# A change to a kernel

A Trainium2 kernel in raw Bass. Each change is traced through the code before it is run; then its result is given, and at the end why.

## The inputs

From the reference program:

~~~python
kernel_name = 'mk_flamingo_gated_d4_seqx_r8_1d4021'
~~~

The reference program's inputs, by name, type and shape:

~~~text
x: float32 [8, 256, 128]
ctx_1024: float32 [8, 256, 128]
mask_BxS2_if0: int32 [8, 256]
g_xattn: float32 [4]
g_ffn: float32 [4]
L0_ffn_ew: float32 [6, 3]
L0_ffn_act_w: float32 [6]
L0_ffn_We: float32 [20, 128, 128]
L0_ffn_be: float32 [20, 128]
L0_ffn_Wq: float32 [6, 128, 128]
L0_ffn_Wk: float32 [6, 128, 128]
L0_ffn_Wv: float32 [6, 128, 128]
L0_ffn_Wo: float32 [6, 128, 128]
L0_ffn_ln_g: float32 [128]
L0_ffn_ln_b: float32 [128]
L1_xattn_ln_gamma: float32 [128]
L1_xattn_ln_beta: float32 [128]
L1_xattn_w_q: float32 [128, 1024]
L1_xattn_w_kv: float32 [128, 2048]
L1_xattn_w_out: float32 [1024, 128]
L1_xattn_b_out: float32 [128]
L1_xattn_gate: float32 [1]
L1_ffn_clip_x: float32 [1]
L1_ffn_clip_down: float32 [1]
L1_ffn_w_gate: float32 [352, 128]
L1_ffn_w_up: float32 [352, 128]
L1_ffn_w_down: float32 [128, 352]
L2_xattn_W: float32 [128, 128]
L2_xattn_b: float32 [128]
L2_ffn_w1: float32 [512, 128]
L2_ffn_b1: float32 [512]
L2_ffn_w2: float32 [128, 512]
L2_ffn_b2: float32 [128]
L3_xattn_Wq: float32 [128, 128]
L3_xattn_bq: float32 [128]
L3_xattn_Wk: float32 [128, 128]
L3_xattn_bk: float32 [128]
L3_xattn_Wv: float32 [128, 128]
L3_xattn_bv: float32 [128]
L3_xattn_Wo: float32 [128, 128]
L3_xattn_bo: float32 [128]
L3_ffn_r1_w: float32 [64, 134]
L3_ffn_r1_b: float32 [64]
L3_ffn_r2_w: float32 [32, 64]
L3_ffn_w_up: float32 [32, 512, 128]
L3_ffn_w_down: float32 [32, 128, 256]
L3_ffn_a_up: float32 [16, 256, 128]
L3_ffn_a_down: float32 [16, 128, 128]
~~~

## The kernel

This version passes the check below. Parts that the changes do not touch are left out, as marked.

~~~python
from contextlib import ExitStack
import numpy as np
import concourse.bass as bass
from concourse import mybir
from concourse.alu_op_type import AluOpType as ALU
F32 = mybir.dt.float32
BF16 = mybir.dt.bfloat16
F32R = mybir.dt.float32r
U32 = mybir.dt.uint32
I32 = mybir.dt.int32
ACT = mybir.ActivationFunctionType
AX = mybir.AxisListType.X
RMAX = bass.bass_isa.ReduceOp.max
ds = bass.ds
P = 128
B, S, D = 8, 256, 128
NT = B * S // P
MASKED = -1.0e30
ROUND = 12582912.0
SLOT, PAD, TOP = 64, 3, 63
WARM = 10
class Flow:
# ... lines 23 to 28 left out
        self.step = SLOT // dh
        self.pairs, self.outs = self.H // 2, self.H // 8
        self.copies = 6 + padded
        self.ring = 4 if node else 3
        self.turns = (5, 6, 7) if node else (5,)
        self.scale = float(dh) ** -0.5
    def own(self, sem):
        n = self.name
        self.parts_in, self.kept = sem(n + "_parts_in"), sem(n + "_kept")
        self.stk_full, self.stk_hi, self.stk_done = sem(n + "_stk_full"), sem(n + "_stk_hi"), sem(n + "_stk_done")
        self.nmax_full, self.nmax_out = sem(n + "_nmax_full"), sem(n + "_nmax_out")
        self.top_in = [sem(n + "_top_in_first"), sem(n + "_top_in_second")]
        self.slots_in = [sem(f"{n}_slots_in_{k}") for k in range(self.ring)]
# ... lines 42 to 54 left out
    def first(self, j):
# ... lines 56 to 106 left out
def flamingo(nc, T, out):
    with ExitStack() as ctx:
        def sb(name, shape, dt=F32, scope=ctx):
            return scope.enter_context(nc.sbuf_tensor(name, shape, dt))
        sems = {}
        def sem(name):
            if name not in sems:
                sems[name] = ctx.enter_context(nc.semaphore(name))
            return sems[name]
        banks = ctx.enter_context(nc.psum_tensor("bank", [P, 8, 512], F32))
        bank = [banks[:, i, :] for i in range(8)]
        bank16 = [b.bitcast(BF16) for b in bank]
        ident = sb("ident", [P, P])
# ... lines 120 to 122 left out
        bmean = sb("bmean", [P, P])
        ones = sb("ones", [P, P])
        gates = sb("gates", [P, 8])
        X = sb("X", [P, NT, D])
        Qf = sb("Qf", [P, NT, D])
        Kf = sb("Kf", [P, NT, D])
        V = sb("V", [P, NT * 16 * 32])
        OT = sb("OT", [P, 2, S])
        O = sb("O", [P, NT, D])
# ... lines 132 to 149 left out
        rope = sb("rope", [P, 2, 2, 4], scope=s0)
# ... lines 151 to 160 left out
        L3.QK, L3.Z, L3.Mf, L3.NMrow, L3.rowk, L3.order = L2.QK, L2.Z, L2.Mf, L2.NMrow, L2.rowk, L2.order
        s4.close()
        stage_done = sem("stage_done")
        dma_in = sem("dma_in")
        dma_out = sem("dma_out")
        full = {"A": sem("full_act"), "D": sem("full_dve")}
        evac = {"A": sem("evac_act"), "D": sem("evac_dve")}
        ln_ask, ln_answer = sem("ln_ask"), sem("ln_answer")
        dve_chain, act_chain, pool_chain = sem("dve_chain"), sem("act_chain"), sem("pool_chain")
        sm_full, max_done = sem("sm_full"), sem("max_done")
        for L in attentions:
            L.own(sem)
        st_full, exp_done, pv_done, norm_done = sem("st_full"), sem("exp_done"), sem("pv_done"), sem("norm_done")
        ot_free, rt_full = sem("ot_free"), sem("rt_full")
        mean_ask, mean_full = sem("mean_ask"), sem("mean_full")
        class Seat:
# ... lines 177 to 183 left out
            def count(self, name, k=1):
                self.n[name] = self.n.get(name, 0) + k
                return self.n[name]
            def link(self, ins):
                self.links += 1
                ins.then_inc(self.chain, 1)
                self.eng.wait_ge(self.chain, self.links)
            def barrier(self):
                self.barriers += 1
                self.eng.drain().then_inc(stage_done, 1)
                self.eng.wait_ge(stage_done, 5 * self.barriers)
            def settle(self):
                for who in "AD":
                    if self.emptied[who]:
                        self.eng.wait_ge(evac[who], self.emptied[who])
            def follow(self):
                for who in "AD":
                    past = [c for w, c in self.uses[:-3] if w == who]
                    if past:
                        self.eng.wait_ge(evac[who], past[-1])
# ... lines 204 to 220 left out
        def rstd_dve(v, var, n, eps, scale):
# ... lines 222 to 225 left out
            d.wait_ge(ln_answer, v.count("ln"))
# ... lines 227 to 232 left out
        def rstd_act(a, n):
            a.eng.wait_ge(ln_ask, a.count("ln"))
# ... lines 235 to 254 left out
        t_full, t_done, u_full, u_done = sem("t_full"), sem("t_done"), sem("u_full"), sem("u_done")
        y_full, y_done = sem("y_full"), sem("y_done")
        wd_in, w_full, w_hi, w_done = sem("wd_in"), sem("w_full"), sem("w_hi"), sem("w_done")
# ... lines 258 to 268 left out
        def flow_sp(s, L, base, rows_out=None):
            e = s.eng
            for kind, u, j in L.events():
# ... lines 272 to 277 left out
                elif kind == "D":
# ... lines 279 to 284 left out
                    rows = slice(SLOT * j, SLOT * (j + 1))
                    for f, pick in enumerate((slice(1, 3), slice(1, 4, 2), slice(0, 3, 2))):
                        e.dma_start(L.QK[SLOT * j + f:SLOT * (j + 1):L.step, u % L.ring].bitcast(F32),
                                    L.Z[rows, u % 2, pick, :].bitcast(F32)).then_inc(L.slots_in[u % L.ring], 16)
        def flow_pool(g, L, base):
            e = g.eng
            for kind, u, j in L.events():
                if kind == "C":
                    if u >= 2:
                        e.wait_ge(L.stk_full, u - 1)
                    for k, src in enumerate((Qf, Kf)):
                        for t in range(2):
                            e.tensor_copy(L.permuted(L.order[:, u % 2, k, t, :], out=True),
                                          L.permuted(src[:, 2 * u + t, :])).then_inc(L.parts_in, 1)
# ... lines 299 to 309 left out
                elif kind == "S" and L.node:
# ... lines 311 to 315 left out
                    for k in range(2):
# ... lines 317 to 320 left out
                        e.tensor_tensor(lo, node, hi.bitcast(F32), ALU.subtract).then_inc(L.parts_in, 1)
        def flow_pe(p, L, base):
# ... lines 323 to 346 left out
            def mask_a(g):
                if g > Pb + 1:
                    pe.wait_ge(max_done, g - 1)
                for t in range(2):
                    o = t * S + t * P
                    for x in range(2):
                        pe.matmul(bank[L.first(g - Pb) + x][:, o:o + P], identb[:, :], cmask[:, 0, :], start=(t == 0), stop=False,
                                  skip_group_check=True)
            for kind, u, j in L.events():
# ... lines 356 to 358 left out
                if kind == "W":
                    b = turning(kind, u, j)
                    pe.wait_ge(wd_in, 2 * u + 2)
                    for k in range(3):
                        e_ = NODES[u][k][0]
                        w = wd[:, k, :] if k < 2 else Wn[:, 2, u, :]
                        pe.matmul(b[:, k * P:(k + 1) * P], WeT[:, e_, :], w, start=True, stop=True,
                                  skip_group_check=True)
                        last = pe.matmul(b[:, 3 * P + k:3 * P + k + 1], w, beT[:, e_:e_ + 1], start=True, stop=True,
                                         skip_group_check=True)
# ... lines 369 to 478 left out
        def flow_act(a, L, base):
# ... lines 480 to 482 left out
            for kind, u, j in L.events():
# ... lines 484 to 492 left out
                elif kind == "O":
                    act.wait_ge(pv_done, (Pb + L.pairs * u) // 2 + 2 * (j + 1))
                    act.copy(OT[:].rearrange("p k q -> p (k q)"), bank[4]).then_inc(ot_free, 1)
# ... lines 496 to 529 left out
        def flow_dve(v, L, base):
# ... lines 531 to 533 left out
            for kind, u, j in L.events():
# ... lines 535 to 577 left out
                elif kind == "W":
                    b = bank[place[kind, u, j]]
                    par = u % 2
# ... lines 581 to 592 left out
        def setup_sp(s):
            e = s.eng
            e.dma_start(X[:], x_rows).then_inc(dma_in, 16)
            e.dma_start(ident[:], T["c_ident"]).then_inc(dma_in, 16)
            e.dma_start(cmaskf[:], T["c_mask"].rearrange("a p k -> p a k")).then_inc(dma_in, 16)
            e.dma_start(bmean[:], T["c_bmean"]).then_inc(dma_in, 16)
            e.dma_start(gates[:, 0:4], T["g_xattn"].rearrange("(a n) -> a n", a=1).to_broadcast([P, 4])).then_inc(dma_in, 16)
            e.dma_start(gates[:, 4:8], T["g_ffn"].rearrange("(a n) -> a n", a=1).to_broadcast([P, 4])).then_inc(dma_in, 16)
# ... lines 601 to 606 left out
        def setup_dve(v):
            v.eng.wait_ge(dma_in, 16 * v.count("in", N_IN))
# ... lines 609 to 611 left out
        def setup_act(a):
            a.eng.wait_ge(dma_in, 16 * a.count("in", N_IN))
            a.eng.activation(gates[:], gates[:], ACT.Tanh)
            a.barrier()
        def loaded(seat, n):
            seat.eng.wait_ge(dma_in, 16 * seat.count("in", n))
        def rotate(seat, src, dst, tmp):
            e = seat.eng
            for j in range(2):
# ... lines 621 to 623 left out
                xe, xo, ye, yo = part(src, 0), part(src, 1), part(dst, 0), part(dst, 1)
# ... lines 625 to 634 left out
        def l0x_sp(s):
# ... lines 636 to 638 left out
            e.dma_start(rope[:], T["c_rope"]).then_inc(dma_in, 16)
            e.dma_start(L0.rowk[:], T["c_rows"]).then_inc(dma_in, 16)
            s.count("in", 4)
            s.barrier()
            def rows_out(b):
                e.wait_ge(norm_done, 2 * L0.outs * (b + 1))
                for j in range(2):
                    e.dma_start(T["s_heads"][b, :, j * P:(j + 1) * P, :].rearrange("h r d -> r h d"),
                                O[:, 2 * b + j, :].rearrange("p (h d) -> p h d", d=8)).then_inc(dma_out, 16)
            flow_sp(s, L0, bases[0], rows_out)
            e.wait_ge(dma_out, 16 * s.count("out", 2 * B))
# ... lines 650 to 664 left out
        def l0x_dve(v):
# ... lines 666 to 671 left out
            d.tensor_reduce(st1[:], xs, AX, ALU.add).then_inc(mean_ask, 1)
# ... lines 673 to 675 left out
            d.tensor_reduce(st1[:], sq, AX, ALU.add).then_inc(mean_ask, 1)
# ... lines 677 to 687 left out
        def l0x_pe(p):
            p.count("in", 4)
            for k in range(2):
                p.eng.wait_ge(mean_ask, k + 1)
                p.eng.matmul(bank[k][:, 0:256], bmean[:], st1[:], start=True, stop=True).then_inc(mean_full, 1)
# ... lines 693 to 704 left out
        def transposes_pe(p, src, who="ADAD"):
            for c, w in enumerate(who):
                p.follow()
                b = p.fill(w)
                for k in range(4):
                    last = p.eng.transpose(bank[b][:, k * P:(k + 1) * P], src(4 * c + k), ident[:, :])
                last.then_inc(full[w], 1)
        def cols_pe(p, weight, srcT, who="ADAD"):
# ... lines 713 to 717 left out
        def rows_pe(p, srcT, weight, who="ADAD"):
# ... lines 719 to 726 left out
        def empty(seat, me, put, who="ADAD"):
            for c, w in enumerate(who):
                b = seat.take(w, me)
                if b is not None:
                    put(c, bank[b][:, :]).then_inc(evac[me], 1)
# ... lines 732 to 734 left out
                return seat.eng.copy(o, b) if me == "A" else seat.eng.tensor_copy(o, b)
# ... lines 736 to 747 left out
                return seat.eng.copy(o, i) if me == "A" else seat.eng.tensor_copy(o, i)
# ... lines 749 to 771 left out
        for c in range(6):
            nsrc = min(c + 1, 5)
            src = c - nsrc
# ... lines 775 to 778 left out
        def l0f_sp(s):
# ... lines 780 to 791 left out
            for dst, src in loads:
                e.dma_start(dst, src).then_inc(dma_in, 16)
# ... lines 794 to 878 left out
        p_full, hi_done, lo_done = sem("p_full"), sem("hi_done"), sem("lo_done")
        vch_full, vch_free = sem("vch_full"), sem("vch_free")
        nm_in, nm_full, nm_free = sem("nm_in"), sem("nm_full"), sem("nm_free")
        l1_sm, l1_max, l1_st, l1_exp, l1_pv = sem("l1_sm"), sem("l1_max"), sem("l1_st"), sem("l1_exp"), sem("l1_pv")
        pair_done, key_sum = sem("pair_done"), sem("key_sum")
        eo_full, eo_copy, et_full, eo_free = sem("eo_full"), sem("eo_copy"), sem("et_full"), sem("eo_free")
# ... lines 885 to 912 left out
        def l1x_sp(s):
            e = s.eng
            for dst, src in ((w_q[:], T["L1_xattn_w_q"]), (w_kv[:], T["L1_xattn_w_kv"]),
# ... lines 916 to 920 left out
                e.dma_start(dst, src).then_inc(dma_in, 16)
# ... lines 922 to 924 left out
        def l1x_pool(g):
            e = g.eng
            def eye(c):
                return bc(ident[:, c:c + 8].unsqueeze(2), [P, 8, P])
# ... lines 929 to 934 left out
            for kind, u, j in order1():
                if kind == "B":
# ... lines 937 to 940 left out
                    e.tensor_tensor(Psum[:, q % 2], Pp[:, q % 4, :, 0:S], Pp[:, q % 4, :, S:2 * S],
                                    ALU.add).then_inc(key_sum, 1)
            g.barrier()
        def l1x_pe(p):
# ... lines 945 to 949 left out
            for kind, u, j in order1():
                g = 4 * u + j
                b, r = u // 2, u % 2
                if kind == "P":
# ... lines 954 to 958 left out
                    pe.matmul(bank[5][:, S:2 * S], w_kv[:, w], ctxA[:, b * S:(b + 1) * S],
                              start=True, stop=True, skip_group_check=True).then_inc(p_full, 1)
# ... lines 961 to 1005 left out
                elif kind == "W":
# ... lines 1007 to 1012 left out
                    for k in range(2):
                        for x in range(2):
                            pe.matmul(y[64 * x:64 * x + 64, 0:S], Vr[:, u % 8, k, 2 * j + x, :],
                                      Pp[:, g % 4, x, k * S:(k + 1) * S], start=(k == 0), stop=(k == 1),
                                      skip_group_check=True)
# ... lines 1018 to 1037 left out
        def l1x_act(a):
# ... lines 1039 to 1045 left out
            for kind, u, j in order1():
                g = 4 * u + j
                if kind == "P":
                    act.wait_ge(p_full, g + 1)
                    act.copy(qk_hi[:, u % 2, j, :], bank[5]).then_inc(hi_done, 1)
                elif kind == "V":
                    act.wait_ge(vch_full, 2 * u + j + 1)
                    act.copy(Vr[:, u % 8, j].rearrange("p h d -> p (h d)"), bank[6]).then_inc(vch_free, 1)
                elif kind == "B":
# ... lines 1055 to 1057 left out
                    act.activation(Pp[:, g % 4], banks[:, 2:4, :], ACT.Exp,
                                   scale=float(DH1) ** -0.5).then_inc(l1_exp, 1)
                elif kind == "E":
                    act.wait_ge(eo_full, u + 1)
                    act.copy(outT[:], bank[6][:, 0:S]).then_inc(eo_copy, 1)
            a.barrier()
        def l1x_dve(v):
# ... lines 1065 to 1073 left out
            for kind, u, j in order1():
# ... lines 1075 to 1077 left out
                if kind == "P":
                    d.wait_ge(hi_done, g + 1)
                    d.tensor_tensor(qk_lo[:, r, j, :], bank[5], qk_hi[:, r, j, :].bitcast(F32),
                                    ALU.subtract).then_inc(lo_done, 1)
                elif kind == "A":
# ... lines 1083 to 1086 left out
                    if j == 3:
# ... lines 1088 to 1093 left out
                        for x in range(2):
                            d.scalar_tensor_tensor(out=NMr[:, :, x, 8:16], in0=m, scalar=-1.0, in1=NMr[:, :, x, 0:8],
                                                   op0=ALU.mult, op1=ALU.subtract).then_inc(nm_in, 1)
# ... lines 1097 to 1107 left out
                elif kind == "T":
                    d.wait_ge(et_full, u + 1)
                    x = X[:, 2 * u:2 * u + 2, :]
                    d.scalar_tensor_tensor(out=x, in0=bank[6][:, S:2 * S].rearrange("p (t c) -> p t c", t=2),
                                           scalar=g1[:, 0:1], in1=x, op0=ALU.mult, op1=ALU.add).then_inc(eo_free, 1)
# ... lines 1113 to 1145 left out
        all_ask, all_done = sem("all_ask"), sem("all_done")
        def ffn_sp(s, Q, lay):
            e = s.eng
            for dst, src in lay:
                e.dma_start(dst, src).then_inc(dma_in, 16)
# ... lines 1151 to 1162 left out
        def ffn_pool(g, Q):
# ... lines 1164 to 1166 left out
            for k in range(2):
                g.eng.wait_ge(all_ask, g.count("all"))
# ... lines 1169 to 1184 left out
        def everywhere(v, k):
            v.eng.drain().then_inc(all_ask, 1)
            v.eng.wait_ge(all_done, v.count("all"))
# ... lines 1188 to 1274 left out
            cp = seat.eng.copy if me == "A" else seat.eng.tensor_copy
# ... lines 1276 to 1285 left out
        def ffn_pe(p, Q):
# ... lines 1287 to 1315 left out
            for i in range(1 if Q.gated else 2):
                last = pe.matmul(b[:, i * P:(i + 1) * P], ones[:, :], diag[:, i], start=True, stop=True,
                                 skip_group_check=True)
            if Q.gated:
                last = pe.matmul(b[:, P:2 * P], ones[:, :], diag[:, 0], start=True, stop=True,
                                 skip_group_check=True)
# ... lines 1322 to 1367 left out
        def x_sp(s, k):
            for dst, src in x_loads(k):
                s.eng.dma_start(dst, src).then_inc(dma_in, 16)
# ... lines 1371 to 1417 left out
        ln_ready, v_blank = sem("ln_ready"), sem("v_blank")
        def x_dve(v, k):
# ... lines 1420 to 1447 left out
            empty(v, "D", put_plain(v, "D", ocol))
            def onto_x(c, b):
                x = X[:, 4 * c:4 * c + 4, :]
                return d.scalar_tensor_tensor(out=x, in0=b.rearrange("p (t c) -> p t c", t=4), scalar=g, in1=x,
                                              op0=ALU.mult, op1=ALU.add)
            empty(v, "D", onto_x, who="DDDD")
            v.barrier()
        E, G, CAP, HID = 32, 16, 80, 64
        assert CAP == int(1.25 * B * S / E)
        NTOK = B * S
        s5 = ExitStack()
        st = sb("st", [P, NT, 8], scope=s5)
        stT = sb("stT", [8, NTOK], scope=s5)
        xfT = sb("xfT", [P, NTOK], scope=s5)
        hr = Pt[0:HID, 0:4, :].rearrange("p i c -> p (i c)")
        r1 = sb("r1", [P, HID], scope=s5)
# ... lines 1464 to 1546 stand in the diff
            loaded(p, 6)
            p.barrier()
            transposes_pe(p, lambda t: Qf[:, t, :])
            for c, w in enumerate("ADAD"):
                b = bank[p.fill(w)]
                for k in range(4):
                    last = pe.transpose(b[0:7, k * P:(k + 1) * P], st[:, 4 * c + k, 0:7], ident[:, :])
                last.then_inc(full[w], 1)
            p.settle()
            for c in range(4):
                b = bank[p.fill("A")]
                o = slice(c * 512, (c + 1) * 512)
                pe.matmul(b[0:HID, :], r1[:, :], xfT[:, o], start=True, stop=False)
# ... lines 1560 to 1562 left out
            for t in range(NT):
                last = pe.matmul(b[:, t * E:(t + 1) * E], hr[:, t * P:(t + 1) * P], r2[:, :], start=True,
                                 stop=True, skip_group_check=True)
            last.then_inc(full["D"], 1)
            p.barrier()
            for c, w in enumerate("ADAD"):
                b = bank[p.fill(w)]
                for k in range(4):
                    last = pe.transpose(b[0:E, k * P:(k + 1) * P], hit[:, 0, 4 * c + k, :], ident[:, :])
                last.then_inc(full[w], 1)
            p.barrier()
            b = bank[p.fill("D")]
            for k in range(2):
                last = pe.transpose(b[0:CAP, k * E:(k + 1) * E], vals[:, k, :], ident[0:E, 0:E])
# ... lines 1577 to 1636 stand in the diff
            rstd_act(a, NT)
            act.wait_ge(ln_ask, a.count("ln"))
            act.activation(col[:, 0:2], col[:, 2:4], ACT.Sqrt).then_inc(ln_answer, 1)
            loaded(a, 6)
            a.barrier()
            empty(a, "A", put_plain(a, "A", xfT))
            for c, w in enumerate("ADAD"):
                b = a.take(w, "A")
                if b is not None:
                    act.copy(stT[0:7, c * 512:(c + 1) * 512], bank[b][0:7, :]).then_inc(evac["A"], 1)
# ... lines 1647 to 1649 left out
            a.take("D", "A")
            act.wait_ge(ln_ask, a.count("ln"))
            act.activation(pr[:], pr[:], ACT.Exp).then_inc(ln_answer, 1)
            a.barrier()
            for c, w in enumerate("ADAD"):
                b = a.take(w, "A")
                if b is not None:
                    act.copy(sc[:, 0, c * 512:(c + 1) * 512], bank[b][0:E, :]).then_inc(evac["A"], 1)
# ... lines 1658 to 1681 stand in the diff
            ln_dve(v, X[:], Qf[:], O[:], 1e-5)
            sh = [P, NT, D]
            mean, dev = st[:, :, 0:1], col[:, 2, :]
            v.link(d.memset(st[:], 1.0))
            v.link(d.tensor_reduce(st[:, :, 0], Qf[:], AX, ALU.add))
            v.link(d.tensor_scalar(st[:, :, 0], st[:, :, 0], 1.0 / D, None, ALU.mult))
            v.link(d.tensor_tensor(O[:], Qf[:], bc(mean, sh), ALU.subtract))
            v.link(d.tensor_tensor(O[:], O[:], O[:], ALU.mult))
            v.link(d.tensor_reduce(col[:, 2], O[:], AX, ALU.add))
            v.link(d.tensor_scalar(col[:, 2], col[:, 2], 1.0 / (D - 1), None, ALU.mult))
            v.link(d.tensor_tensor(O[:], Qf[:], Qf[:], ALU.mult))
            v.link(d.tensor_reduce(col[:, 3], O[:], AX, ALU.add))
# ... lines 1694 to 1696 left out
            v.link(d.tensor_scalar(O[:], Qf[:], 1e-6, None, ALU.is_lt))
            v.link(d.scalar_tensor_tensor(out=O[:], in0=Qf[:], scalar=-1e-6, in1=O[:], op0=ALU.is_gt, op1=ALU.mult))
            v.link(d.tensor_reduce(st[:, :, 5], O[:], AX, ALU.add))
            v.link(d.tensor_scalar(st[:, :, 5], st[:, :, 5], 1.0 / D, None, ALU.mult))
            d.wait_ge(ln_answer, v.count("ln"))
# ... lines 1702 to 1715 left out
                    d.tensor_copy(stT[0:7, c * 512:(c + 1) * 512], bank[b][0:7, :]).then_inc(evac["D"], 1)
# ... lines 1717 to 1723 left out
            d.tensor_tensor(pr[:], lg, bc(m.unsqueeze(2), she), ALU.subtract).then_inc(evac["D"], 1)
            v.settle()
            d.drain().then_inc(ln_ask, 1)
            d.wait_ge(ln_answer, v.count("ln"))
            v.link(d.tensor_reduce(m, pr[:], AX, ALU.add))
            v.link(d.reciprocal(m, m))
            v.link(d.tensor_tensor(pr[:], pr[:], bc(m.unsqueeze(2), she), ALU.mult))
# ... lines 1731 to 1736 left out
            v.link(d.tensor_copy(i2[:], i8[:, :, 0:2].rearrange("p t a -> p a t")))
            for k in range(2):
                last = d.tensor_tensor(hit[:, k], bc(iotaE[:].unsqueeze(1), she),
                                       bc(i2[:, k].unsqueeze(2), she), ALU.is_equal)
            v.link(last)
            v.link(d.tensor_tensor(hit[:, 0], hit[:, 0], hit[:, 1], ALU.add))
            v.link(d.tensor_tensor(pr[:], pr[:], hit[:, 0], ALU.mult))
            v.link(d.scalar_tensor_tensor(out=hit[:, 0], in0=hit[:, 0], scalar=-1.0, in1=pr[:],
# ... lines 1745 to 1750 stand in the diff
                b = v.take(w, "D")
                if b is not None:
                    d.tensor_copy(sc[:, 0, c * 512:(c + 1) * 512], bank[b][0:E, :]).then_inc(evac["D"], 1)
            v.settle()
            for k in range(CAP // 8):
                o = slice(8 * k, 8 * k + 8)
                a_, b_ = sc[:, k % 2, :], sc[:, 1 - k % 2, :]
                v.link(d.max(vals[:, 0, o], a_))
                v.link(d.max_index(idx[:, o], vals[:, 0, o], a_))
                if k < CAP // 8 - 1:
                    v.link(d.match_replace(b_, vals[:, 0, o], a_, -3.0e38))
            v.link(d.tensor_scalar(vals[:, 0], vals[:, 0], 0.0, None, ALU.max))
            v.link(d.tensor_copy(vals[:, 1], idx[:]))
            v.barrier()
# ... lines 1765 to 1828 stand in the diff
            s = Seat(sp)
            setup_sp(s)
            l0x_sp(s)
            l0f_sp(s)
            l0f_end(s)
            l1x_sp(s)
            ffn_sp(s, QUANTS[0], ffn_loads(QUANTS[0]))
            x_sp(s, 2)
# ... lines 1837 to 1891 left out
            x_act(a, 3)
            moe_act(a)
def constants():
    r = np.arange(P)
    above = r[:, None] < r[None, :]
    mask = np.stack([np.where(above, MASKED, 0.0), np.where(above.T, MASKED, 0.0)]).astype(np.float32)
    bmean = np.where(r[:, None] // 16 == r[None, :] // 16, 1.0 / D, 0.0).astype(np.float32)
    div = np.array([10000.0 ** (i / 8) for i in range(0, 8, 2)], np.float32)
# ... lines 1900 to 1906 stand in the diff
    from concourse import mybir as _mybir
    from concourse.bass_utils import run_bass_kernel_spmd as _run
    nc = _bacc.Bacc("TRN2", target_bir_lowering=False, num_devices=1)
    laid = {k: _np.ascontiguousarray(v) for k, v in inputs.items()}
    def by_head(a):
        a = a.reshape(B, 16, 2, P, 8).transpose(3, 0, 2, 1, 4)
        return _np.ascontiguousarray(a).reshape(P, NT, D)
    laid["x_heads"] = by_head(laid["x"])
    laid["ctx_heads"] = by_head(laid["ctx_1024"])
    laid["ctxT"] = _np.ascontiguousarray(laid["ctx_1024"].reshape(-1, D).T)
    laid["L0_WeT"] = _np.ascontiguousarray(laid["L0_ffn_We"].transpose(2, 0, 1))
    laid["beT"] = _np.ascontiguousarray(laid["L0_ffn_be"].T)
    laid["L2_b1"] = _np.ascontiguousarray(laid["L2_ffn_b1"].reshape(4, P).T)
    laid["L2_WT"] = _np.ascontiguousarray(laid["L2_xattn_W"].T)
    for n in "qkvo":
# ... lines 1922 to 1939 stand in the diff
    return r.results[0]["x_out"]
~~~

## The check

Each version is built for the chip and then run in the instruction-level simulator with its race detector on. The run must end, and the outputs must be finite and agree with the reference within bounds. A version can fail by a data race, a semaphore race, a deadlock, NaN or inf, wrong values, a read of memory that it has not written, or a refusal by the build. The simulator fills memory that was never written with NaN and refuses most reads of bytes that still belong to an earlier tile. The race detector takes semaphore waits and drains, with what follows from them, as order. Queue order serves between TensorE's matmuls and transposes, except in the row-tile case below; on another engine it does not order a compute instruction's write after an earlier compute instruction's read, whatever the distance. It also counts as data races, when nothing orders them, two engines on one PSUM bank and 32-partition quadrant, reads included; two matmuls from different row tiles of one tiling mode into one bank and quadrant; and two Pool instructions in which different Q7 cores both read or both write the same 16 partitions, the cores being counted from each operand's start partition. A wait on an engine's compute instruction covers its earlier compute instructions. Most reads of SBUF or PSUM bytes last written under another tensor's name are refused, padding included.

## Change 1, to the kernel above

~~~diff
--- before.py
+++ after.py
@@ -1464,83 +1464,102 @@
         r1s = sb("r1s", [8, HID], scope=s5)
         r2 = sb("r2", [HID, E], scope=s5)
         iotaE = sb("iotaE", [P, E], scope=s5)
-        iotaT = V[:, 0:NTOK]
         pr = sb("pr", [P, NT, E], scope=s5)
         hit = sb("hit", [P, 2, NT, E], scope=s5)
         t8 = sb("t8", [P, NT, 8], scope=s5)
         i8 = sb("i8", [P, NT, 8], U32, scope=s5)
         i2 = sb("i2", [P, 2, NT], scope=s5)
         col = sb("col", [P, 4, NT], scope=s5)
-        XG = sb("XG", [P, NT, D + 1], scope=s5)
+        XG = sb("XG", [P, NT, D + 2], scope=s5)
         vals = sb("vals", [E, 2, CAP], scope=s5)
         idx = sb("idx", [E, CAP], U32, scope=s5)
         slot = sb("slot", [CAP, 2, E], scope=s5)
         sloti = sb("sloti", [CAP, E], U32, scope=s5)
-        xg = sb("xg", [CAP, 4, D + 1], scope=s5)
+        xg = sb("xg", [CAP, 4, D + 2], scope=s5)
         xeT = sb("xeT", [P, 2, CAP], scope=s5)
-        Wup = sb("Wup", [P, 2, 2, 512], scope=s5)
-        Wdn = sb("Wdn", [P, 2, 2, 2, D], scope=s5)
-        Aup = sb("Aup", [P, 2, 256], scope=s5)
-        Adn = sb("Adn", [P, 2, D], scope=s5)
         sil = sb("sil", [P, 2, 3, CAP], scope=s5)
         he = sb("he", [P, 2, 3, CAP], scope=s5)
-        wsl = sb("wsl", [CAP, 2], scope=s5)
-        ye = sb("ye", [CAP, 2, D], scope=s5)
-        yb = sb("yb", [CAP, 2, 2, D], F32R, scope=s5)
+        ye = sb("ye", [CAP, 4, D], scope=s5)
+        dsti = sb("dsti", [CAP, 4], U32, scope=s5)
+        rowS = sb("rowS", [CAP, E], scope=s5)
+        live = sb("live", [CAP, E], scope=s5)
+        dump = sb("dump", [CAP, 1], scope=s5)
+        NW, WV = 9, 4
+        Wg = sb("Wg", [P, NW - WV, 1920], scope=s5)
         with ExitStack() as s6:
             sc = sb("sc", [E, 2, NTOK], scope=s6)
-        sel = sb("sel", [CAP, 2, NTOK], F32R, scope=s5)
+        Yl = sb("Yl", [P, NT, 2, D], scope=s5)
         s5.close()
         m_xt_full, m_xt_free = sem("m_xt_full"), sem("m_xt_free")
         m_up_full, m_sil, m_h = sem("m_up_full"), sem("m_sil"), sem("m_h")
-        m_y_full, m_yb, m_sel, m_comb = sem("m_y_full"), sem("m_yb"), sem("m_sel"), sem("m_comb")
-        m_w = [sem("m_w_even"), sem("m_w_odd")]
+        m_y_full, m_rows = sem("m_y_full"), sem("m_rows")
+        m_w = [sem(f"m_weights{i}") for i in range(NW)]
         m_g = [sem(f"m_gathered{i}") for i in range(4)]
-        m_chain = sem("m_chain")
+        m_put = [sem(f"m_put{i}") for i in range(4)]
+        m_fin = [sem(f"m_final{i}") for i in range(4)]
+        m_zero, m_x = sem("m_zero"), sem("m_x")
         xg_out = sem("xg_out")
+        def weights(g):
+            i = g % NW
+            return V[:, 1920 * i:1920 * (i + 1)] if i < WV else Wg[:, i - WV, :]
         def moe_loads():
             return [(r1[:], T["L3_r1T"][0:D]), (r1s[0:6], T["L3_r1T"][D:D + 6]),
                     (r1s[6:7], T["L3_ffn_r1_b"].rearrange("(a n) -> a n", a=1)), (r2[:], T["L3_r2T"]),
                     (iotaE[:], T["c_iota"][:, 0:E].to_broadcast([P, E])),
-                    (iotaT, T["c_iota"].to_broadcast([P, NTOK]))]
+                    (dump[:], T["c_iota"][:, 0:CAP].rearrange("a n -> n a"))]
         def moe_sp(s):
             e = s.eng
             for dst, src in moe_loads():
                 e.dma_start(dst, src).then_inc(dma_in, 16)
             s.count("in", 6)
-            def load_group(g, par):
-                for dst, src in ((Wup[:, par], T["L3_upT"][ds(g, 1)].rearrange("a p e j -> p (a e) j")),
-                                 (Wdn[:, par].rearrange("p e k c -> p (e k) c"),
-                                  T["L3_downT"][ds(g, 1)].rearrange("a p x c -> p (a x) c")),
-                                 (Aup[:, par], T["L3_aupT"][ds(g, 1)].rearrange("a p j -> p (a j)")),
-                                 (Adn[:, par], T["L3_adnT"][ds(g, 1)].rearrange("a p j -> p (a j)"))):
-                    e.dma_start(dst, src).then_inc(m_w[par], 16)
-            load_group(0, 0)
-            load_group(1, 1)
+            e.dma_start(T["s_y"][0:2 * NTOK].rearrange("(p r) c -> p (r c)", p=P),
+                        T["c_zero"].to_broadcast([P, 2 * NTOK * D // P])).then_inc(m_zero, 16)
+            for i in range(5):
+                e.dma_start(weights(i), T["L3_experts"][i]).then_inc(m_w[i], 16)
             s.barrier()
             s.barrier()
             e.dma_start(T["s_rows"].rearrange("(t p) c -> p t c", p=P), XG[:]).then_inc(xg_out, 16)
+            for i in range(5, NW):
+                e.dma_start(weights(i), T["L3_experts"][i]).then_inc(m_w[i], 16)
             e.wait_ge(xg_out, 16)
+            e.wait_ge(m_zero, 16)
             s.barrier()
             s.barrier()
-            with e.Fori(0, (G - 2) // 2) as i:
-                for par in range(2):
-                    e.wait_ge(m_y_full, 2 * (2 * i + par + 1))
-                    load_group(2 * i + par + 2, par)
-            s.barrier()
+            for i in range(NW, G):
+                e.wait_ge(m_y_full, 2 * (i - NW + 1))
+                e.dma_start(weights(i), T["L3_experts"][i]).then_inc(m_w[i % NW], 16)
+            for u in range(4):
+                e.wait_ge(m_put[u], 16 * (E // 4))
+            for c in range(4):
+                e.dma_start(Yl[:, 4 * c:4 * c + 4],
+                            T["s_y"][1024 * c:1024 * (c + 1)].rearrange("(t p a) c -> p t a c", p=P, a=2)
+                            ).then_inc(m_fin[c], 16)
+            for c in range(4):
+                e.wait_ge(m_x, c + 1)
+                e.dma_start(out.rearrange("b (t p) c -> p (b t) c", p=P)[:, 4 * c:4 * c + 4],
+                            X[:, 4 * c:4 * c + 4]).then_inc(dma_out, 16)
+            s.count("out", 4)
             s.barrier()
         def moe_pool(g):
             e = g.eng
             g.count("in", 6)
             for _ in range(4):
                 g.barrier()
-            for k in range(E):
-                if k >= 4:
-                    e.wait_ge(m_yb, 3 * (k - 3))
+            def gather(k):
                 e.indirect_dma_start(out=xg[:, k % 4, :], out_offset=None, in_=T["s_rows"],
                                      in_offset=bass.IndirectOffsetOnAxis(ap=sloti[:, k:k + 1], axis=0)
                                      ).then_inc(m_g[k % 4], 16)
-            g.barrier()
+            for k in range(4):
+                gather(k)
+            for k in range(E):
+                e.wait_ge(m_rows, 2 * k + 2)
+                if k >= 1:
+                    e.wait_ge(m_put[(k - 1) % 4], 16 * ((k - 1) // 4 + 1))
+                e.indirect_dma_start(out=T["s_y"],
+                                     out_offset=bass.IndirectOffsetOnAxis(ap=dsti[:, k % 4:k % 4 + 1], axis=0),
+                                     in_=ye[:, k % 4, :], in_offset=None).then_inc(m_put[k % 4], 16)
+                if k + 4 < E:
+                    gather(k + 4)
             g.barrier()
         def moe_pe(p):
             pe = p.eng
@@ -1577,60 +1596,43 @@
             last.then_inc(full["D"], 1)
             p.settle()
             p.barrier()
-            def turn(e, u):
-                pe.wait_ge(m_g[u], 4 * (e - u) + 16)
-                if not isinstance(e, int) or e >= 1:
+            def turn(e):
+                pe.wait_ge(m_g[e % 4], 16 * (e // 4) + 16)
+                if e >= 1:
                     pe.wait_ge(m_xt_free, e)
-                pe.transpose(bank[4][:, 0:CAP], xg[:, u, 0:D], ident[0:CAP, 0:CAP]).then_inc(m_xt_full, 1)
-            def up(e, u, par):
-                q = u % 2
-                if u % 2 == 0:
-                    pe.wait_ge(m_w[par], 16 * (e - 2 * par) + 64)
+                pe.transpose(bank[4][:, 0:CAP], xg[:, e % 4, 0:D], ident[0:CAP, 0:CAP]).then_inc(m_xt_full, 1)
+            def up(e):
+                q, g = e % 2, e // 2
+                w = weights(g)
+                pe.wait_ge(m_w[g % NW], 16 * (g // NW) + 16)
                 pe.wait_ge(m_xt_free, e + 1)
-                o = bank[5 + q]
+                if e >= 2:
+                    pe.wait_ge(m_h, 2 * e - 2)
                 for k in range(6):
-                    w = (Wup[:, par, q, k * P:(k + 1) * P] if k < 2 else Aup[:, par, 0:P] if k == 2 else
-                         Wup[:, par, q, (k - 1) * P:k * P] if k < 5 else Aup[:, par, P:2 * P])
-                    last = pe.matmul(o[:, k * CAP:(k + 1) * CAP], w, xeT[:, q, :], start=True, stop=True,
-                                     skip_group_check=True)
+                    o = q * 512 + k * P if k < 2 else 1536 if k == 2 else q * 512 + (k - 1) * P if k < 5 else 1664
+                    last = pe.matmul(bank[5 + q][:, k * CAP:(k + 1) * CAP], w[:, o:o + P], xeT[:, q, :], start=True,
+                                     stop=True, skip_group_check=True)
                 last.then_inc(m_up_full, 1)
-            def down(e, u, par):
-                q = u % 2
+            def down(e):
+                q = e % 2
+                w = weights(e // 2)
                 pe.wait_ge(m_h, 2 * e + 2)
-                if not isinstance(e, int) or e >= 1:
-                    pe.wait_ge(m_yb, 3 * e)
+                if e >= 2:
+                    pe.wait_ge(m_rows, 2 * e - 2)
                 for k in range(3):
-                    w = Wdn[:, par, q, k] if k < 2 else Adn[:, par]
-                    last = pe.matmul(bank[7][0:CAP, 0:D], he[:, q, k, :], w, start=(k == 0), stop=(k == 2))
+                    o = 1024 + q * 256 + k * P if k < 2 else 1792
+                    last = pe.matmul(bank[2 + q][0:CAP, 0:D], he[:, q, k, :], w[:, o:o + P], start=(k == 0),
+                                     stop=(k == 2))
                 last.then_inc(m_y_full, 1)
-            def combine(e, u, first=False, end=False):
-                q = u % 2
-                pe.wait_ge(m_yb, 3 * e + 3)
-                pe.wait_ge(m_sel, e + 1)
-                for c in range(4):
-                    for k in range(2):
-                        last = pe.matmul(bank[c][:, :], yb[:, q, k, :], sel[:, q, c * 512:(c + 1) * 512],
-                                         start=(first and k == 0), stop=(end and k == 1), skip_group_check=True)
-                last.then_inc(m_comb, 1)
-            def step(e, u, par, first=False, left=4):
-                down(e, u, par)
-                if left > 1:
-                    up(e + 1, (u + 1) % 4, ((u + 1) % 4) // 2)
-                if left > 2:
-                    turn(e + 2, (u + 2) % 4)
-                combine(e, u, first, left == 1)
-            turn(0, 0)
-            up(0, 0, 0)
-            turn(1, 1)
-            for u in range(4):
-                step(u, u, u // 2, first=(u == 0))
-            with pe.Fori(1, E // 4 - 1) as i:
-                for u in range(4):
-                    step(4 * i + u, u, u // 2)
-            for u in range(4):
-                step(E - 4 + u, u, u // 2, left=4 - u)
-            p.barrier()
-            transposes_pe(p, lambda t: xfT[:, t * P:(t + 1) * P], who="DDDD")
+            turn(0)
+            turn(1)
+            up(0)
+            for e in range(E):
+                if e + 2 < E:
+                    turn(e + 2)
+                if e + 1 < E:
+                    up(e + 1)
+                down(e)
             p.barrier()
         def moe_act(a):
             act = a.eng
@@ -1658,24 +1660,20 @@
             a.barrier()
             a.take("D", "A")
             a.barrier()
-            def front(e, u):
-                q = u % 2
+            def across(e):
                 act.wait_ge(m_xt_full, e + 1)
-                if not isinstance(e, int) or e >= 2:
+                if e >= 2:
                     act.wait_ge(m_up_full, e - 1)
-                act.copy(xeT[:, q, :], bank[4][:, 0:CAP]).then_inc(m_xt_free, 1)
+                act.copy(xeT[:, e % 2, :], bank[4][:, 0:CAP]).then_inc(m_xt_free, 1)
+            across(0)
+            for e in range(E):
+                if e + 1 < E:
+                    across(e + 1)
                 act.wait_ge(m_up_full, e + 1)
-                if not isinstance(e, int) or e >= 2:
+                if e >= 2:
                     act.wait_ge(m_h, 2 * e - 2)
-                act.activation(sil[:, q], bank[5 + q][:, 0:3 * CAP].rearrange("p (k s) -> p k s", k=3),
+                act.activation(sil[:, e % 2], bank[5 + e % 2][:, 0:3 * CAP].rearrange("p (k s) -> p k s", k=3),
                                ACT.Silu).then_inc(m_sil, 1)
-            for u in range(4):
-                front(u, u)
-            with act.Fori(1, E // 4) as i:
-                for u in range(4):
-                    front(4 * i + u, u)
-            a.barrier()
-            empty(a, "A", None, who="DDDD")
             a.barrier()
         def moe_dve(v):
             d = v.eng
@@ -1745,6 +1743,7 @@
                                           op0=ALU.add, op1=ALU.add))
             v.link(d.tensor_tensor(m.unsqueeze(2), t8[:, :, 0:1], t8[:, :, 1:2], ALU.add))
             v.link(d.reciprocal(XG[:, :, D:D + 1], m.unsqueeze(2)))
+            d.tensor_copy(XG[:, :, D + 1:D + 2], i2[:, 0].unsqueeze(2))
             v.link(d.tensor_copy(XG[:, :, 0:D], Qf[:]))
             v.barrier()
             for c, w in enumerate("ADAD"):
@@ -1765,64 +1764,46 @@
             b = v.take("D", "D")
             v.link(d.tensor_copy(slot[:], bank[b][0:CAP, 0:2 * E].rearrange("p (a e) -> p a e", a=2)))
             d.tensor_copy(sloti[:], slot[:, 1]).then_inc(evac["D"], 1)
+            v.link(d.tensor_scalar(dump[:], dump[:], 2.0, float(2 * NTOK), ALU.mult, ALU.add))
+            d.tensor_scalar(live[:], slot[:, 0], 0.0, None, ALU.is_gt)
+            v.link(d.tensor_scalar(rowS[:], slot[:, 1], 2.0, dump[:], ALU.mult, ALU.subtract))
+            v.link(d.tensor_tensor(rowS[:], rowS[:], live[:], ALU.mult))
+            v.link(d.tensor_scalar(rowS[:], rowS[:], dump[:], None, ALU.add))
             v.settle()
             v.barrier()
-            def front(e, u):
-                q = u % 2
+            def front(e):
+                q = e % 2
                 d.wait_ge(m_sil, e + 1)
-                if not isinstance(e, int) or e >= 2:
+                if e >= 2:
                     d.wait_ge(m_y_full, e - 1)
                 b = bank[5 + q][:, 3 * CAP:6 * CAP].rearrange("p (k s) -> p k s", k=3)
                 d.tensor_tensor(he[:, q, 0:2], sil[:, q, 0:2], b[:, 0:2], ALU.mult).then_inc(m_h, 1)
                 d.scalar_tensor_tensor(out=he[:, q, 2], in0=sil[:, q, 2], scalar=0.05, in1=b[:, 2],
                                        op0=ALU.mult, op1=ALU.mult).then_inc(m_h, 1)
-            def choose(e, u):
-                if not isinstance(e, int) or e >= 2:
-                    d.wait_ge(m_comb, e - 1)
-                d.tensor_scalar(sel[:, u % 2, :], iotaT[0:CAP, :], slot[:, 1, ds(e, 1)], None,
-                                ALU.is_equal).then_inc(m_sel, 1)
-            def back(e, u):
-                q = u % 2
-                d.wait_ge(m_g[u], 4 * (e - u) + 16)
-                d.tensor_tensor(wsl[:, q:q + 1], xg[:, u, D:D + 1], slot[:, 0, ds(e, 1)], ALU.mult).then_inc(m_yb, 1)
-                d.wait_ge(m_yb, 3 * e + 1)
+            def back(e):
+                u = e % 4
+                d.wait_ge(m_g[u], 16 * (e // 4) + 16)
+                if e >= 4:
+                    d.wait_ge(m_put[u], 16 * (e // 4))
+                d.scalar_tensor_tensor(out=dsti[:, u:u + 1], in0=xg[:, u, D + 1:D + 2], scalar=iotaE[0:CAP, e:e + 1],
+                                       in1=rowS[:, e:e + 1], op0=ALU.not_equal, op1=ALU.add).then_inc(m_rows, 1)
                 d.wait_ge(m_y_full, e + 1)
-                if not isinstance(e, int) or e >= 2:
-                    d.wait_ge(m_comb, e - 1)
-                y = ye[:, q, :]
-                d.tensor_scalar(y, bank[7][0:CAP, 0:D], wsl[:, q:q + 1], None, ALU.mult).then_inc(m_chain, 1)
-                d.wait_ge(m_chain, e + 1)
-                d.tensor_copy(yb[:, q, 0], y).then_inc(m_yb, 1)
-                d.wait_ge(m_yb, 3 * e + 2)
-                d.tensor_tensor(yb[:, q, 1], y, yb[:, q, 0].bitcast(F32), ALU.subtract).then_inc(m_yb, 1)
-            def step(e, u, end=False):
-                back(e, u)
-                if not end:
-                    front(e + 1, (u + 1) % 4)
-                    choose(e + 1, (u + 1) % 4)
-            front(0, 0)
-            choose(0, 0)
-            for u in range(4):
-                step(u, u)
-            with d.Fori(1, E // 4 - 1) as i:
-                for u in range(4):
-                    step(4 * i + u, u)
-            for u in range(4):
-                step(E - 4 + u, u, end=(u == 3))
-            d.wait_ge(m_comb, E)
+                d.tensor_scalar(ye[:, u, :], bank[2 + e % 2][0:CAP, 0:D], xg[:, u, D:D + 1], slot[:, 0, e:e + 1],
+                                ALU.mult, ALU.mult).then_inc(m_rows, 1)
+            front(0)
+            for e in range(E):
+                if e + 1 < E:
+                    front(e + 1)
+                back(e)
+            g = gates[:, 7:8]
             for c in range(4):
-                d.tensor_copy(xfT[:, c * 512:(c + 1) * 512], bank[c][:, :])
-            v.barrier()
-            g = gates[:, 7:8]
-            def onto_x(c, b):
-                x = X[:, 4 * c:4 * c + 4, :]
-                return d.scalar_tensor_tensor(out=x, in0=b.rearrange("p (t c) -> p t c", t=4), scalar=g, in1=x,
-                                              op0=ALU.mult, op1=ALU.add)
-            empty(v, "D", onto_x, who="DDDD")
+                x, y = X[:, 4 * c:4 * c + 4], O[:, 4 * c:4 * c + 4]
+                d.wait_ge(m_fin[c], 16)
+                v.link(d.tensor_tensor(y, Yl[:, 4 * c:4 * c + 4, 0], Yl[:, 4 * c:4 * c + 4, 1], ALU.add))
+                d.scalar_tensor_tensor(out=x, in0=y, scalar=g, in1=x, op0=ALU.mult, op1=ALU.add).then_inc(m_x, 1)
             v.barrier()
         def finish_sp(s):
-            s.eng.dma_start(out.rearrange("b (t p) c -> p (b t) c", p=P), X[:]).then_inc(dma_out, 16)
-            s.eng.wait_ge(dma_out, 16 * s.count("out", 1))
+            s.eng.wait_ge(dma_out, 16 * s.count("out", 0))
         block = ctx.enter_context(nc.Block())
         @block.sync
         def _(sp):
@@ -1900,7 +1881,7 @@
     ang = (np.arange(S, dtype=np.float32)[:, None] / div).reshape(2, P, 4).transpose(1, 0, 2)
     rope = np.stack([np.cos(ang), np.sin(ang)], 1).astype(np.float32)
     rows = np.stack([r % 64 == PAD, r % 64 == TOP], 1).astype(np.float32)
-    return {"c_rows": rows, "c_iota": np.arange(B * S, dtype=np.float32)[None, :], "c_ident": np.eye(P, dtype=np.float32), "c_mask": mask, "c_bmean": bmean, "c_rope": rope}
+    return {"c_rows": rows, "c_zero": np.zeros((1, 2 * B * S * D // P), np.float32), "c_iota": np.arange(B * S, dtype=np.float32)[None, :], "c_ident": np.eye(P, dtype=np.float32), "c_mask": mask, "c_bmean": bmean, "c_rope": rope}
 def kernel(**inputs):
     import numpy as _np
     import concourse.bacc as _bacc
@@ -1922,18 +1903,18 @@
         laid[f"L3_W{n}T"] = _np.ascontiguousarray(laid[f"L3_xattn_W{n}"].T)
     laid["L3_r1T"] = _np.ascontiguousarray(laid["L3_ffn_r1_w"].T)
     laid["L3_r2T"] = _np.ascontiguousarray(laid["L3_ffn_r2_w"].T)
-    laid["L3_upT"] = _np.ascontiguousarray(laid["L3_ffn_w_up"].reshape(16, 2, 512, D).transpose(0, 3, 1, 2))
-    laid["L3_downT"] = _np.ascontiguousarray(
-        laid["L3_ffn_w_down"].reshape(16, 2, D, 2, P).transpose(0, 4, 1, 3, 2)).reshape(16, P, 4, D)
-    laid["L3_aupT"] = _np.ascontiguousarray(laid["L3_ffn_a_up"].transpose(0, 2, 1))
-    laid["L3_adnT"] = _np.ascontiguousarray(laid["L3_ffn_a_down"].transpose(0, 2, 1))
+    up_ = laid["L3_ffn_w_up"].reshape(16, 2, 512, D).transpose(0, 3, 1, 2).reshape(16, D, 1024)
+    down_ = laid["L3_ffn_w_down"].reshape(16, 2, D, 2, P).transpose(0, 4, 1, 3, 2).reshape(16, P, 512)
+    laid["L3_experts"] = _np.ascontiguousarray(
+        _np.concatenate([up_, down_, laid["L3_ffn_a_up"].transpose(0, 2, 1), laid["L3_ffn_a_down"].transpose(0, 2, 1)], 2))
     laid.update(constants())
     arrays, T = {}, {}
     for name, a in laid.items():
         arrays[f"in_{name}"] = a
         T[name] = nc.dram_tensor(f"in_{name}", a.shape, _mybir.dt.from_np(a.dtype), kind="ExternalInput").ap()
     T["s_heads"] = nc.dram_tensor("s_heads", (B, 16, S, 8), F32, kind="Internal").ap()
-    T["s_rows"] = nc.dram_tensor("s_rows", (B * S, D + 1), F32, kind="Internal").ap()
+    T["s_rows"] = nc.dram_tensor("s_rows", (B * S, D + 2), F32, kind="Internal").ap()
+    T["s_y"] = nc.dram_tensor("s_y", (2 * B * S + 2 * 80, D), F32, kind="Internal").ap()
     out = nc.dram_tensor("x_out", (B, S, D), F32, kind="ExternalOutput").ap()
     flamingo(nc, T, out)
     r = _run(nc, [arrays], core_ids=[0])
~~~

### Trace

1. The diff, in its order.
   - Allocations: `iotaT`, `Wup`, `Wdn`, `Aup`, `Adn`, `wsl`, `yb` and `sel` go. `XG` and `xg` widen to D+2 and `ye` gets 4 slots. `dsti`, `rowS`, `live`, `dump`, `Wg` and `Yl` are new.
   - Semaphores: `m_rows`, nine `m_w`, four each of `m_put` and `m_fin`, `m_zero`, `m_x`.
   - SP: zeroing of `s_y`, a nine-slot weight ring, loads of `Yl`, output in four pieces.
   - Pool: four gathers, then a scatter and a gather per expert.
   - PE: unrolled `turn`/`up`/`down` on banks 4, 5/6, 2/3; no combine.
   - ACT: `across` and Silu. DVE: `XG` column D+1, row numbers, `front`/`back`, final sum.
   - Host: `c_zero`, `L3_experts`, `s_rows`, `s_y`.

2. Space. `Wg` is 5·1920·4 = 38400 bytes, against 8192+4096+2048+1024 = 15360 for the four weight tiles removed. `ye` adds 1024, `yb` frees 2048, and `Yl` (16·2·128·4 = 16384) equals the old `sel` and lies where `sc` lay. Net growth is near 22 KiB. The visible s5 tensors come to about 99 KB and the visible lasting ones, `X` to `O`, to 67584 bytes. Lines 132 to 149 are left out, so the total cannot be formed; what shows is below the 208 KiB the Trainium skill gives as usable on its SBUF page.

3. Weight ring. `V` has 16·16·32 = 8192 elements; slots 0 to 3 end at 7680. Slots 4 to 8 are `Wg[:, 0..4]`. Host row: 1024+512+256+128 = 1920. In `up`, q=1: k=0 at 512, k=1 at 640, k=2 at 1536, k=3 at 768, k=4 at 896, k=5 at 1664, the old slices. `down`, q=1: 1280, 1408, 1792. The layouts agree.

4. Can a reload overwrite weights in use? i=9 waits `m_y_full` ≥ 2: downs 0 and 1, the last readers of group 0, are done. i=15 waits 14, experts 12 and 13, group 6, slot 6. PE waits 16 for g<9 and 32 for g≥9. The second DMA on a slot is issued only after the PE passed the first wait, so no count has two sources. Closed.

5. Early loads go to `V` and `Wg[:, 0]` before the first barrier of this stage. The old code loaded `iotaT` in `V` and `Wup` at the same point, after the barrier that ends the preceding stage (`x_dve` shows it). All reads go through the names `V` and `Wg`. The rest of `V` beyond 2048 has no visible reader in this stage.

6. Barriers. SP: 2+2+1 = 5. Pool: 4+1 = 5. PE: after the loads, the logits, `hit`, `vals`, and at the end, 5. ACT: after `loaded`, Exp, `sc`, the take, the end, 5. DVE prints four (XG, vals, rows, end) and one lies in left-out lines that the diff does not alter. Each engine loses exactly one. `finish_sp` waits 16·`count("out", 0)`, which includes the 4 counted. Consistent.

7. Is `s_y` written before it is read? The rearranged zero target is [128, 32·128 = 4096] and `c_zero` is 1 × 4096. Rows 0 to 4095 are covered. SP waits `m_zero` before its third barrier and Pool scatters after its fourth, so zeroing precedes every scatter. `Yl` reads only rows below 4096; the 160 extra rows are never read.

8. Row numbers. `dump` becomes 2n+4096, linked; DVE already used `iotaE`, whose load shares the count of six. `rowS` = (2·token − dump)·live + dump: live slots give 2·token, dead ones 4096+2n. All stay below 2^24, so fp32 is exact. `live` is unlinked, but the next link is on a later DVE instruction and covers it. `dsti` adds 1 when the expert is not `i2[:, 0]`. The largest is 4096+158+1 = 4255, inside 4256 rows.

9. Repeated destinations in one scatter? The Trainium skill's DMA page says that indices must be unique within one DMA. Live slots hold distinct tokens for one expert and dead slots have distinct n. Across experts, a token's first choice writes row 2t and its second 2t+1. Dropped choices keep zero. Non-chosen tokens score −1 and clamp to 0, so `is_gt` 0 marks them dead. Closed.

10. `XG` column D+1: `i2` was linked long before. The copy has no link, but the copy of `Qf` after it has, and then a barrier precedes the `s_rows` store. All 130 columns are written. `xg` rows are 130 wide on both sides.

11. Pool. k=0: wait `m_rows` 2, put 0, gather 4 into xg slot 0. That count means back(0) has read its xg columns and waited `m_y_full` 1, after turn(0) and down(0). k=1 waits `m_put[0]` 16, so puts never overlap. k=31 waits `m_rows` 64 and `m_put[2]` 16·8 = 128. Does `ye` survive? back(4) waits `m_put[0]` ≥ 16 before writing `dsti` and `ye` slot 0; back(31) waits `m_put[3]` ≥ 112, put 27. Gather 4 can raise `m_g[0]` only after both waits at 16 were met. Closed.

12. Deadlock. PE: turn 0, turn 1 (needs across 0), up 0, turn 2 (needs across 1), up 1, down 0 (`m_h` 2). ACT: across 0, across 1, Silu 0, across 2 (`m_up_full` 1), Silu 1. DVE: front 0, front 1 (`m_sil` 2: turn 2 and up 1 precede down 0), back 0. Middle, e=10: turn 12 needs gather 12, issued after put 8, which needs back 8; DVE has passed it once down 8 ran. down 10 needs `m_rows` 18, back 8. Last: down 31 needs `m_h` 64 and `m_rows` 60. No cycle.

13. Buffers and banks. Bank 4: turn e waits `m_xt_free` e. Banks 5/6: up(2) waits `m_h` 2, whose DVE work waited Silu 0. Banks 2/3: down(2) waits `m_rows` 2, back(0). `xeT`: across(2) waits up(0). `sil`: Silu(2) waits `m_h` 2. `he`: front(2) waits `m_y_full` 1. Each waits for its latest reader, and ACT and DVE never share a bank unordered. Six blocks of 80 use 480 columns.

14. Operands. `tensor_scalar` takes two fp32 [80,1] pointers, same dtype as the skill's VectorE page requires, one PSUM tensor input. The fp32 result into U32 `dsti` is a conversion as for `sloti`. The `dump` load has a last dimension of one element, 80 tiny runs; slow, but nothing shown forbids it.

15. Ending. SP waits 128 on all four `m_put` before loading `Yl`. `sc` under `Yl` was last used before two barriers. Rows `(t p a)` with a=2 match 2·token + choice. DVE waits `m_fin[c]`, links the sum, and updates X with `m_x`; SP stores piece c after c+1. The `O` pieces are disjoint and their old readers lie before barriers.

16. Weighing. No fault was found. The riskiest new access is the scatter into `s_y`, closed by `e.wait_ge(m_put[(k - 1) % 4], ...)`, `m_zero` before the barrier, and SP's waits for 128. What remains open is the unseen part of the space total and builder details. The forecast is a pass.

Verdict before the run: it passes the check (chance of passing: 82 in 100).

### Result

The version passed the check. It also gave the right result on a Trainium2 chip.

## Why change 1 passed

A near version failed with a data race:

~~~text
RaceCondition: Single-core race (core 0)
WRITE(s_y) without proper synchronization with prior op WRITE(s_y) that updates m_put2 to 16, but this WRITE only waited on m_put2 >= 0. Both are SDMA packets (numbered per (queue, engine) ring, over the whole run, in the order their producers registered them): prior is packet #8 on SWDGE queue 0 (qPoolDynamic) engine 0; current is packet #10 on SWDGE queue 0 (qPoolDynamic) engine 0: same ring (engine 0), but no packet from #8 up to (not including) #10 carries DMB or WB, and a bit on the later packet itself orders nothing before it. Remedy: DMB or WB on the earlier packet (or one between them) [cut]
[cut]
~~~

From that version to this one:

~~~diff
--- before.py
+++ after.py
@@ -1554,4 +1554,6 @@
             for k in range(E):
                 e.wait_ge(m_rows, 2 * k + 2)
+                if k >= 1:
+                    e.wait_ge(m_put[(k - 1) % 4], 16 * ((k - 1) // 4 + 1))
                 e.indirect_dma_start(out=T["s_y"],
                                      out_offset=bass.IndirectOffsetOnAxis(ap=dsti[:, k % 4:k % 4 + 1], axis=0),
~~~

The scatter of each expert writes `s_y`. Live slots of different experts land on different rows, since `dsti` is twice the token plus its choice. Dead slots go to `4096 + 2n`, plus 1 when the `not_equal` term is true. Two experts can therefore have the same dump row in two scatters, with nothing in the row numbers to keep them apart. The order comes from `e.wait_ge(m_put[(k - 1) % 4], 16 * ((k - 1) // 4 + 1))`, which makes every scatter wait for the full count of the one before.

The near version differs only by lacking this wait. Its message names two writes of `s_y`, the prior one raising `m_put2` to 16 (the scatter of k = 2) while the later waited only on `m_put2 >= 0`. The later is likely k = 3, which the message does not name. Both lie on one ring, and the message says that this orders nothing here, since no packet from the earlier up to the later carries DMB or WB. The Trainium skill's page on DMA bandwidth and descriptors agrees: DMAs through one engine are not ordered, and only the full completion count is. That rule decides the case.

The waits on `m_put` in `back` come four experts later: they protect `ye` and `dsti`, and through `m_rows` they order a scatter after the one four experts before it, but not after its neighbours. Whether the missing wait would harm a chip result was not run; no load reads the dump rows.

The trace in hindsight. The forecast was right. Step 11 decided it: it quotes the wait on the previous put and concludes that "puts never overlap", and step 16 calls the scatter the riskiest new access and names that line among those that close it. Step 9 treats repeats inside one scatter and live rows across experts, but does not say that dump rows repeat across experts, which is what makes the wait necessary. Step 2 (the space total), step 5 (other readers of `V`) and step 6 (the fifth DVE barrier) rested partly on left-out lines, and step 14 on the `dump` load and the U32 conversion being accepted. The pass settles the space, the barrier count and that acceptance.

To carry over. When a change scatters results to DRAM with several indirect DMAs, check whether two of them can name the same row, spare rows for unused slots included, and that each waits for the full completion count of the earlier one, since sharing a queue does not order them.
